# A change to a kernel

A Trainium2 kernel in raw Bass. Each change is traced through the code before it is run; then its result is given, and at the end why.

## The inputs

From the reference program:

~~~python
kernel_name = 'mk_conv_attn_hybrid_d2_conv_nchw96_2a633c'
~~~

The reference program's inputs, by name, type and shape:

~~~text
x: float32 [32, 96, 56, 56]
L0_conv_w1: float32 [576, 96, 1, 1]
L0_conv_g1: float32 [576]
L0_conv_b1: float32 [576]
L0_conv_w2: float32 [576, 1, 3, 3]
L0_conv_g2: float32 [576]
L0_conv_b2: float32 [576]
L0_conv_w3: float32 [96, 576, 1, 1]
L0_conv_g3: float32 [96]
L0_conv_b3: float32 [96]
L1_attn_w1: float32 [192, 96]
L1_attn_bn1_gamma: float32 [192]
L1_attn_bn1_beta: float32 [192]
L1_attn_bn1_mean: float32 [192]
L1_attn_bn1_var: float32 [192]
L1_attn_r: float32 [192, 192]
L1_attn_i: float32 [192, 192]
L1_attn_rb: float32 [192]
L1_attn_ib: float32 [192]
L1_attn_w2: float32 [96, 192]
L1_attn_bn2_gamma: float32 [96]
L1_attn_bn2_beta: float32 [96]
L1_attn_bn2_mean: float32 [96]
L1_attn_bn2_var: float32 [96]
L1_ffn_W1: float32 [384, 96]
L1_ffn_b1: float32 [384]
L1_ffn_W2: float32 [96, 384]
L1_ffn_b2: float32 [96]
~~~

## The kernel

This version passes the check below. Parts that the changes do not touch are left out, as marked.

~~~python
from contextlib import ExitStack
import numpy as np
import concourse.bass as bass
from concourse import mybir
ALU = mybir.AluOpType
ACT = mybir.ActivationFunctionType
AX = mybir.AxisListType
F32 = mybir.dt.float32
F16 = mybir.dt.float16
F8 = mybir.dt.float8e5
C = 96
PL = 576
GRP = 5
W = 56
TOK = W * W
PW = W + 2
ROWS = 8
CH = ROWS * W
# ... lines 19 to 22 left out
KH = W // 2 + 1
KP = 32
NJ = W // 2
TP = 2 * W
EPS = 1e-5
UN = PL // 64
SL = W // 2 + 1
QS = 7
QN = QS * W
NQ = TOK // QN
CS = 9
CN = CS * W
NP4 = NJ // 4
def wait_count(eng, sem, value):
    if isinstance(value, int) and value <= 0:
        return
    eng.wait_ge(sem, value)
def tables():
    n1, p2 = np.divmod(np.arange(TP), 2)
    k1 = np.arange(KH)
    t1 = np.zeros((TP, NJ, 2, 2, KP))
    t4 = np.zeros((2, 2, KP, NJ, W, 2))
    half = np.where((k1 == 0) | (k1 == KH - 1), 0.5, 1.0)[:, None]
    for j in range(NJ):
        for b in range(2):
# ... lines 48 to 52 left out
            n = 56 * np.arange(W) + 2 * j + b
# ... lines 54 to 56 left out
    k2 = np.arange(W)
    n2 = 2 * np.arange(NJ)[None, :] + np.arange(2)[:, None]
    th = 2 * np.pi * ((n2[:, :, None] * k2) % W) / W
    co, si = np.cos(th) / W, np.sin(th) / W
    g2 = np.zeros((2, 2, NJ, 2, W))
    g2[:, 0, :, 0], g2[:, 0, :, 1] = co, -si
    g2[:, 1, :, 0], g2[:, 1, :, 1] = si, co
    g3 = np.zeros((2, W, 2, 2, NJ))
# ... lines 65 to 72 left out
    return {
        "t1": t1.transpose(0, 1, 4, 2, 3).reshape(TP, NJ * 128).astype(f), "t4": t4.transpose(2, 0, 1, 3, 4, 5).reshape(128, NJ * TP).astype(f),
        "g2": g2.reshape(TP, TP).astype(f), "g3": g3.reshape(TP, TP).astype(f),
# ... lines 76 to 78 left out
def build(nc, x4, cw1, g1, b1, cw2, g2, b2, cw3, g3, b3, aw1, bn1g, bn1b, bn1m, bn1v, ar, ai, arb, aib,
# ... lines 80 to 91 left out
    with keep:
        def sb(name, shape, dt=F32, ctx=keep):
            return ctx.enter_context(nc.sbuf_tensor(name, shape, dt))
# ... lines 95 to 102 left out
        diag = sb("diag", [128, 2, 6])
# ... lines 104 to 122 left out
        def bn_finish(dve, link, mean, var, gamma, beta, al, out_s, out_b, tmp, s_var, s_std, base):
            link(nc.vector.tensor_scalar(tmp[0], var, al, al, ALU.mult, ALU.mult))
            nc.vector.tensor_scalar(tmp[0], tmp[0], EPS, None, ALU.add).then_inc(s_var, 1)
            dve.wait_ge(s_std, base + 1)
            link(nc.vector.reciprocal(tmp[1], tmp[0]))
            link(nc.vector.tensor_tensor(tmp[1], tmp[1], gamma, ALU.mult))
            link(nc.vector.tensor_scalar(out_s, tmp[1], al, None, ALU.mult))
            link(nc.vector.tensor_tensor(tmp[1], mean, out_s, ALU.mult))
            link(nc.vector.tensor_tensor(out_b, beta, tmp[1], ALU.subtract))
        st = ExitStack()
        with st:
# ... lines 134 to 194 left out
            for k, v in enumerate((ar, ai)):
                loads.append((diag[:, 0, k:k + 1], bass.AP(v.tensor, v.offset, [[H + 1, 128], [1, 1]])))
                for q in range(2):
                    loads.append((diag[64 * q:64 * q + 64, 1, k:k + 1],
                                  bass.AP(v.tensor, v.offset + 128 * (H + 1), [[H + 1, 64], [1, 1]])))
            for k, v in enumerate((arb, aib)):
                loads.append((diag[:, 0, 2 + k:3 + k], col(v)[0:128, :]))
                for q in range(2):
                    loads.append((diag[64 * q:64 * q + 64, 1, 2 + k:3 + k], col(v)[128:H, :]))
# ... lines 204 to 246 left out
            def _(dve):
# ... lines 248 to 259 left out
                for k, n in enumerate((C * PL, 9 * PL, C * PL)):
                    f = n // C
                    dve.wait_ge(s_abs, k + 1)
                    nc.vector.tensor_reduce(rows[:, 0:1], flat_abs[:, 0:f], AX.X, ALU.add).then_inc(s_rows, 1)
                    dve.wait_ge(s_tot, 2 * k + 1)
                    link(nc.vector.tensor_scalar(thr[:, k, 0:1], ps[0][:, 0:1], 1.0 / n, 0.7, ALU.mult, ALU.mult))
                    link(nc.vector.tensor_scalar(thr[:, k, 1:2], thr[:, k, 0:1], -1.0, None, ALU.mult))
                    link(nc.vector.tensor_scalar(flat_m[:, 0:f], flat_abs[:, 0:f], thr[0:C, k, 0:1], None, ALU.is_gt))
                    link(nc.vector.tensor_reduce(rows[:, 1:2], flat_m[:, 0:f], AX.X, ALU.add))
                    link(nc.vector.tensor_tensor(flat_m[:, 0:f], flat_m[:, 0:f], flat_abs[:, 0:f], ALU.mult))
                    nc.vector.tensor_reduce(rows[:, 2:3], flat_m[:, 0:f], AX.X, ALU.add).then_inc(s_rows, 1)
# ... lines 271 to 273 left out
                    link(nc.vector.tensor_tensor(alpha[:, k:k + 1], ps[1][:, 1:2], low[:, 1:2], ALU.mult))
                def ternary(dst, src, p, n, k):
                    link(nc.vector.tensor_scalar(low[0:p, 0:n], src, thr[0:p, k, 1:2], None, ALU.is_lt))
                    link(nc.vector.scalar_tensor_tensor(out=dst, in0=src, scalar=thr[0:p, k, 0:1], in1=low[0:p, 0:n],
                                                        op0=ALU.is_gt, op1=ALU.subtract))
# ... lines 279 to 284 left out
                nc.vector.tensor_scalar(abn[:, :, 3:4], abn[:, :, 3:4], EPS, None, ALU.add).then_inc(s_var, 1)
                dve.wait_ge(s_std, 1)
                for h in range(2):
                    g, b, m, v = (abn[:, h, k:k + 1] for k in range(4))
                    link(nc.vector.reciprocal(asc[:, 0, :], v))
                    link(nc.vector.tensor_tensor(asc[:, 1, :], asc[:, 0, :], g, ALU.mult))
                    link(nc.vector.tensor_scalar(aw1n[:, h, 0:C], aw1n[:, h, 0:C], asc[:, 1, :], None, ALU.mult))
                    link(nc.vector.tensor_reduce(asc[:, 2, :], aw1n[:, h, 0:C], AX.X, ALU.add))
                    link(nc.vector.tensor_scalar(asc[:, 2, :], asc[:, 2, :], 1.0 / C, None, ALU.mult))
                    link(nc.vector.tensor_scalar(aw1n[:, h, 0:C], aw1n[:, h, 0:C], asc[:, 2, :], None, ALU.subtract))
                    link(nc.vector.tensor_tensor(asc[:, 2, :], m, asc[:, 1, :], ALU.mult))
                    link(nc.vector.tensor_tensor(aw1n[:, h, C:C + 1], b, asc[:, 2, :], ALU.subtract))
                nc.vector.tensor_scalar(abn2[:, 3:4], abn2[:, 3:4], EPS, None, ALU.add).then_inc(s_var, 1)
# ... lines 298 to 300 left out
                link(nc.vector.tensor_tensor(asc[:, 1, :], asc[:, 0, :], g, ALU.mult))
                link(nc.vector.tensor_scalar(aw2n[:, :], aw2n[:, :], asc[:, 1, :], None, ALU.mult))
                link(nc.vector.tensor_tensor(asc[:, 2, :], m, asc[:, 1, :], ALU.mult))
                link(nc.vector.tensor_tensor(w2shift[:, :], b, asc[:, 2, :], ALU.subtract))
# ... lines 305 to 318 left out
                for k in range(2):
                    link(nc.vector.tensor_scalar(diag[:, :, 4 + k:5 + k], diag[:, :, 1 - k:2 - k], -1.0, None, ALU.mult))
        st = ExitStack()
        with st:
            xa = sb("xa", [C, 2, TOK], ctx=st)
            xT = sb("xT", [TP, 2, 4, C + 1], ctx=st)
# ... lines 325 to 329 left out
            tps = [st.enter_context(nc.psum_tensor(f"tps{k}", [TP, 4, 128], F32)) for k in range(2)]
# ... lines 331 to 355 left out
            def gram_tensor(pe, i):
                for m in range(2):
                    for g in range(NG + 1):
                        n = i * (2 * NG) + NG * m
                        if g < NG:
# ... lines 361 to 363 left out
                            for k in range(4):
                                at = (4 * g + k) * TP
                                ins = nc.tensor.transpose(tps[g % 2][:, k, 0:C], xa[:, m, at:at + TP], ident[0:C, 0:C])
# ... lines 367 to 391 left out
            def gram_scalar(act, i):
                for m in range(2):
                    for g in range(NG):
# ... lines 395 to 397 left out
                        nc.scalar.activation(xT[:, g % 2, :, 0:C], tps[g % 2][:, :, 0:C], ACT.Copy).then_inc(copied, 1)
# ... lines 399 to 406 left out
            def gram_vector(dve, i):
                for m in range(2):
                    dve.wait_ge(xt_used, i * (2 * NG) + NG * (m + 1))
                    dve.wait_ge(added, i * 2 + m)
                    nc.vector.tensor_tensor(gacc[:, :], gacc[:, :], gps[m][:, 0:C + 1], ALU.add).then_inc(added, 1)
            @block.vector
            def _(dve):
# ... lines 414 to 423 left out
                nc.vector.tensor_tensor(gacc[:, :], gacc[:, :], gps[0][:, 0:C + 1], ALU.add).then_inc(added, 1)
                dve.wait_ge(xt_used, 2 * NG)
                dve.wait_ge(added, 1)
                nc.vector.tensor_tensor(gacc[:, :], gacc[:, :], gps[1][:, 0:C + 1], ALU.add).then_inc(added, 1)
                for i in range(1, NP):
                    gram_vector(dve, i)
                for k, (a, n) in enumerate(((0, 512), (512, 64))):
                    dve.wait_ge(s_y, k + 1)
                    link(nc.vector.tensor_tensor(prod[:, a:a + n], t1e[:, a:a + n], yps[k][0:C, 0:n], ALU.mult))
# ... lines 433 to 437 left out
                link(nc.vector.tensor_scalar(mean, yps[0][:, 0:UN], 1.0 / COUNT, None, ALU.mult))
                link(nc.vector.tensor_scalar(var, yps[0][:, UN:2 * UN], 1.0 / COUNT, None, ALU.mult))
                link(nc.vector.tensor_tensor(gtmp[0][:, :], mean, mean, ALU.mult))
                link(nc.vector.tensor_tensor(var, var, gtmp[0][:, :], ALU.subtract))
# ... lines 442 to 444 left out
                for e in range(2):
                    link(nc.vector.tensor_scalar(s1m[:, e, :, :], s1[:, :, :], lane[:, 33 - e:34 - e], None, ALU.mult))
        st = ExitStack()
        with st:
            xin = sb("xin", [C, 2, TOK], ctx=st)
            xhi = sb("xhi", [C, 2, W, W], F16, ctx=st)
            xlo = sb("xlo", [C, 2, W, W], F16, ctx=st)
# ... lines 452 to 519 left out
            def conv1_tensor(pe, i, v):
# ... lines 521 to 525 left out
                for k in range(4):
                    for part in (xhi, xlo):
                        for q in range(4):
# ... lines 529 to 532 left out
                            else:
                                rows = slice(1 - y, W - y, W - 2)
                            cols = CN if k < 3 else 2 * W
# ... lines 536 to 539 left out
            def depthwise(pe, i, v):
# ... lines 541 to 544 left out
                for r in range(2):
# ... lines 546 to 548 left out
                    for part in (hhi, hlo):
                        for da in range(2):
                            for dx in range(3):
                                for g in range(2):
                                    half = slice(64 * g, 64 * g + 64)
                                    for j in range(2):
                                        a0 = QS * (2 * r + j) + da
                                        ins = nc.tensor.matmul(
                                            dw[64 * j:64 * j + 64, r, g, 0:QN],
                                            taps[half, u, da, dx, :, :].rearrange("p y c -> p (y c)"),
                                            part[half, s, a0:a0 + QS, dx:dx + W], start=(k == 0), stop=(k == 11))
# ... lines 560 to 587 left out
            def xhi_scalar(act, j, m, c):
# ... lines 589 to 591 left out
                nc.scalar.activation(to, xin[:, m, c * CH:c * CH + CH], ACT.Copy).then_inc(xhi_ready, 1)
            def xlo_pool(pool, j, m, c):
# ... lines 594 to 596 left out
                nc.gpsimd.tensor_tensor(to, xin[:, m, c * CH:c * CH + CH], hi, ALU.subtract).then_inc(xlo_ready, 1)
            def copy_first(act, i, v):
# ... lines 599 to 602 left out
                nc.scalar.activation(z2[:, v % 3, :, 0, :], dw[:, 0, :, 0:QN], ACT.Copy).then_inc(za_done, 1)
            def conv_scalar(act, i, before, more):
                for v in range(NV):
# ... lines 606 to 609 left out
                    src = c1[:, 0:3, 0:CN].rearrange("p k (a b) -> p k a b", b=W)
                    to = h32[:, s, 1:1 + 3 * CS, 1:1 + W].rearrange("p (k a) b -> p k a b", k=3)
                    nc.scalar.activation(to, src, ACT.Relu, bias=s1[:, 1, u:u + 1], scale=s1[:, 0, u:u + 1]
                                         ).then_inc(h_ready, 1)
                    act.wait_ge(c1_full, n * 4 + 4)
                    for e in range(2):
                        nc.scalar.activation(h32[:, s, (SL - 1) * e, 1:1 + W], c1[:, 3, W * e:W * e + W], ACT.Relu,
                                             bias=s1m[:, e, 1, u:u + 1], scale=s1m[:, e, 0, u:u + 1]
# ... lines 618 to 638 left out
            def conv_pool(pool, i, more):
                for v in range(NV):
# ... lines 641 to 647 left out
                    nc.gpsimd.tensor_tensor(to, h, hi, ALU.subtract).then_inc(lo_ready, 1)
# ... lines 649 to 679 left out
            def _(dve):
# ... lines 681 to 689 left out
                link(nc.vector.tensor_scalar(wv[:, 0, 0, :, :], w[:, :, 0, :], even, None, ALU.mult))
                link(nc.vector.tensor_scalar(wv[:, 0, 1, :, :], w[:, :, 0, :], odd, None, ALU.mult))
                link(nc.vector.tensor_scalar(wv[:, 1, 0, :, :], w[:, :, 2, :], even, None, ALU.mult))
                link(nc.vector.tensor_scalar(wv[:, 1, 1, :, :], w[:, :, 2, :], odd, None, ALU.mult))
                link(nc.vector.scalar_tensor_tensor(out=wv[:, 0, 0, :, :], in0=w[:, :, 1, :], scalar=odd,
                                                    in1=wv[:, 0, 0, :, :], op0=ALU.mult, op1=ALU.add))
                link(nc.vector.scalar_tensor_tensor(out=wv[:, 1, 1, :, :], in0=w[:, :, 1, :], scalar=even,
                                                    in1=wv[:, 1, 1, :, :], op0=ALU.mult, op1=ALU.add))
                one = lane[:, 0:32].unsqueeze(1).broadcast_to([128, UN * 3, 32])
                for da in range(2):
                    for y in range(2):
                        to = taps[:, :, da, :, y, :]
                        v = wv[:, da, y, :, :].unsqueeze(3).broadcast_to([128, UN, 3, 32])
                        nc.vector.tensor_tensor(to, one.rearrange("p (u x) c -> p u x c", u=UN), v,
                                                ALU.mult).then_inc(s_taps, 1)
# ... lines 705 to 717 left out
                link(nc.vector.tensor_tensor(sq, m, m, ALU.mult))
                nc.vector.tensor_tensor(e, e, sq, ALU.add).then_inc(s_mix, 1)
                dve.wait_ge(s_mixed, 1)
                link(nc.vector.tensor_scalar(mvt[:, :, :].rearrange("p t k -> p (t k)"), c1[:, 0, 0:2 * GRP], 0.25,
                                             None, ALU.mult))
                link(nc.vector.tensor_tensor(gtmp[0][:, :], mvt[:, :, 0], mvt[:, :, 0], ALU.mult))
                link(nc.vector.tensor_tensor(gtmp[0][:, :], mvt[:, :, 1], gtmp[0][:, :], ALU.subtract))
# ... lines 725 to 728 left out
        with st:
# ... lines 730 to 777 left out
            def project_scalar(act, i):
                for q in range(4):
                    for m in range(2):
                        act.wait_ge(ldm[q][m], i * 16 + 16)
                        for t in (2, 3, 0, 1):
                            v = z2m[:, q, 4 * m + t, :]
                            nc.scalar.activation(v, v, ACT.Relu, bias=s2[:, 1, t:t + 1], scale=s2[:, 0, t:t + 1]
                                                 ).then_inc(h2_ready, 1)
                    v = z2m[:, q, 8, :]
                    nc.scalar.activation(v, v, ACT.Relu, bias=s2[:, 1, 4:5], scale=s2[:, 0, 4:5]).then_inc(h2_ready, 1)
# ... lines 788 to 798 left out
            def _(pool):
                for n in range(4 * NP):
                    for m in range(2):
# ... lines 802 to 804 left out
                        nc.gpsimd.tensor_tensor(lo, h32, hi, ALU.subtract).then_inc(lo_ready, 1)
# ... lines 806 to 841 left out
            def project_vector(dve, i):
                for c in range(NQ):
# ... lines 844 to 846 left out
                    for m in range(2):
                        n = (i * NQ + c) * 2 + m + 1
                        bank = pps[(2 * c + m) % 8]
                        dve.wait_ge(p_full, n)
                        if c % 4 == 0 and m == 0:
                            wait_count(dve, stz[h], i * 32)
                        to = z3[:, h, m, c % 2, :].rearrange("p (a b) -> p a b", b=W)[:, o:o + 2 * QS - 1:2, :]
                        nc.vector.tensor_copy(to, bank[:, 0:QN].rearrange("p (a b) -> p a b", b=W)
                                              ).then_inc(z3_ready, 1)
                        nc.vector.bn_stats(stats[:, i, m, c * 6:c * 6 + 6], bank[:, 0:QN]).then_inc(s_stat, 1)
            @block.vector
            def _(dve):
                chain = [0]
                def link(ins):
                    chain[0] += 1
                    ins.then_inc(s_ch, 1)
                    dve.wait_ge(s_ch, chain[0])
                nc.vector.tensor_copy(w3h[:, :, :], w3T[:, 2:4, :]).then_inc(w3_ready, 1)
                for m in range(2):
                    split_vector(dve, 0, m)
                for i in range(NP):
                    project_vector(dve, i)
                dve.wait_ge(s_stat, NB * NQ)
                link(nc.vector.bn_aggr(mv[:, :], stats[:, :, :, :]))
                bn_finish(dve, link, mv[:, 0:1], mv[:, 1:2], bnp3[:, 0:1], bnp3[:, 1:2], alpha[0:C, 2:3],
                          s3[0:C, 0, :], s3[0:C, 1, :], (gtmp[0][:, :], gtmp[1][:, :]), s_var, s_std, 0)
        early.close()
        st = ExitStack()
        with st:
            tokens_stage(nc, st, NB, x, out, z3_d, t_d, a_d, c_d, t1_d, t4_d, g2_d, g3_d, mean_w, s3, w1a, w2p, w2q,
                         w2shift, diag, fq1, fq2, fqb1, fqb2, epsc)
NT = 2000
LAGS = 5
PLACES = {'load_in': (0, 143, 286, 429, 571, 714, 863),
 'act_bn3': (305, 464, 576, 733, 861, 1027, 1160),
 'pool_y': (325, 483, 595, 752, 880, 1046, 1179),
 'store_t': (1247,),
 'act_square1': (1674, 1957),
 'mean1': (1904, 2033),
 'square1': (1924, 2048),
 'act_mean1': (1946, 2066),
 'dve_var1': (1990, 2193),
 'act_std1': (2022, 2220),
 'row1': (2046, 2236),
 'w1': (2206, 2254, 2305, 2384, 2531, 2661, 2745, 2816, 2941, 2994, 3114, 3211, 3281, 3344),
 'dve_rstd1': (2233, 2279, 2326, 2404, 2626, 2686, 2772, 2894, 2962, 3019, 3149, 3236, 3302, 3366),
 'act_h': (2239, 2285, 2331, 2444, 2632, 2700, 2783, 2900, 2967, 3044, 3188, 3249, 3319, 3403),
 'stage1': (2270, 2400, 2547, 2599, 2761, 2832, 2888, 3010, 3142, 3227, 3297, 3360, 3435, 3531),
 'act_a': (2296, 2456, 2583, 2621, 2795, 2853, 2911, 3057, 3201, 3261, 3332, 3416, 3513, 3553),
 'store_a': (2469, 2634, 2883, 3070, 3274, 3429, 3566),
 'load_b': (3677, 3692, 3901, 4187),
# ... lines 898 to 903 stand in the diff
 'dve_wz': (4532, 4761, 4913, 5114, 5448, 5614, 5711, 5826),
 'stage3': (4584, 4780, 4979, 5167, 5498, 5628, 5736, 5840),
 'dve_c': (4675, 4802, 5055, 5241, 5546, 5653, 5795, 5862),
 'store_c': (4816, 5257, 5667, 5878),
 'load_d': (4916, 5472, 5766, 6038),
 'load_t': (5342, 5408, 5578, 5602, 5826, 5867, 6091),
 'stage4': (6191, 6239, 6291, 6369, 6421, 6516, 6568),
 'dve_residual': (6221, 6268, 6313, 6392, 6470, 6547, 6633),
 'act_square2': (6409, 6651),
 'mean2': (6439, 6680),
 'square2': (6458, 6695),
 'act_mean2': (6485, 6716),
 'dve_var2': (6511, 6779),
 'act_std2': (6537, 6810),
 'dve_rstd2': (6561, 6829),
 'spread_mean': (6798, 7195, 7481, 7755),
 'spread_rstd': (6961, 7248, 7552, 7798),
 'dve_centre': (6815, 6901, 7211, 7225, 7514, 7528, 7777),
 'dve_norm': (7025, 7041, 7276, 7290, 7567, 7581, 7813),
 'mlp1': (7060, 7066, 7112, 7134, 7140, 7163, 7318, 7324, 7381, 7387, 7433, 7456, 7611, 7617, 7646, 7653, 7708, 7714,
          7830, 7836, 7859),
 'act_h16': (7070, 7082, 7122, 7144, 7155, 7181, 7346, 7370, 7396, 7429, 7443, 7467, 7622, 7632, 7657, 7668, 7719,
             7730, 7840, 7851, 7869),
 'dve_bias1': (7086, 7096, 7156, 7165, 7173, 7203, 7362, 7384, 7417, 7462, 7471, 7481, 7636, 7646, 7671, 7683, 7733,
               7744, 7854, 7867, 7883),
 'dve_relu1': (7181, 7254, 7428, 7492, 7691, 7755, 7895),
 'mlp2': (7267, 7330, 7462, 7517, 7720, 7780, 7947),
 'act_o': (7289, 7358, 7485, 7539, 7743, 7802, 7993),
 'dve_bias2': (7308, 7374, 7542, 7561, 7791, 7832, 8020),
 'pool_out': (7317, 7382, 7551, 7577, 7800, 7841, 8029),
 'store_out': (8104,)}
def tokens_stage(nc, st, NB, x, out, z3_d, t_d, a_d, c_d, t1_d, t4_d, g2_d, g3_d, mean_w, s3, w1a, w2p, w2q, w2shift,
                 diag, fq1, fq2, fqb1, fqb2, epsc):
    def sb(name, shape, dt=F32):
        return st.enter_context(nc.sbuf_tensor(name, shape, dt))
    def sem(name):
        return st.enter_context(nc.semaphore(name))
    t1c = sb("t1c", [TP, NJ, 128])
    t4c = sb("t4c", [128, NJ, TP])
    g2c = sb("g2c", [TP, TP])
    g3c = sb("g3c", [TP, TP])
    row1 = sb("row1", [128, C])
    zin = sb("zin", [C, 3, CH])
    xin = sb("x_tok", [C, 3, CH])
    y = sb("y", [C + 1, 2, NJ, W, 2])
    sq = sb("sq", [C, 4, CH])
    m2a = sb("m2a", [128, CH])
    va = sb("va", [128, CH])
    rt = sb("rt", [TP, 2, 2, 1])
    h = sb("h", [TP, 2, 2 * H])
    a = sb("a", [128, 2, 4, H])
# ... lines 955 to 960 stand in the diff
    cc = sb("cc", [TP, 2, 8, C])
    d = sb("d", [128, NJ, C])
    tb = sb("tb", [C, TOK])
    m2b = sb("m2b", [128, CH])
    mrow = sb("mrow", [128, 2, CH])
    rrow = sb("rrow", [128, 2, CH])
    xc = sb("xc", [C, 2, CH])
    yq = sb("yq", [C, NCH, CH], F8)
    h16 = sb("h16", [128, 2, MT, CH], F16)
    hq = sb("hq", [128, 2, MT, CH], F8)
    o16 = sb("o16", [C, 4, CH], F16)
    onat = sb("onat", [C, W, W])
    WB, SB, X, CB, OB, L0, L1 = [
        st.enter_context(nc.psum_tensor(f"bank_{k}", [128, n, 512], F32))
        for k, n in (("w1", 1), ("s1", 1), ("x", 2), ("c", 1), ("o", 1), ("l0", 1), ("l1", 1))]
    LL = (L0, L1)
    xs = X[:, :, :].rearrange("p a (s c) -> p (a s) c", c=128)
    s_const, s_init, s_settled = sem("tables_loaded"), sem("constants_set"), sem("settled")
    ld_in = [sem(f"loaded_in{k}") for k in range(3)]
    bn3_done, y_done, st_t = sem("bn3_done"), sem("y_done"), sem("t_stored")
    sq1_done, sum1_full, m1_done, var1_done, max1_done, std1_done, ld_row = (
        sem(k) for k in ("ln1_squared", "ln1_sums", "ln1_mean2", "ln1_var", "ln1_var_max", "ln1_std", "ln1_row"))
    w1_full, rt_done, h_done, s1_full, a_done = (
        sem(k) for k in ("w1_done", "rstd_tokens", "h_done", "stage1_done", "a_copied"))
    st_a = [sem(f"a_stored{k}") for k in range(NP4)]
    ld_b = [sem(f"loaded_b{k}") for k in range(4)]
    x_full, ace_done, s0_done, sd_done, s1p_done, d1_done, r_done, z_done = (
        sem(k) for k in ("spectrum", "spectrum_scaled", "sum_real", "diff_real", "sum_imag", "diff_imag", "relu_plus",
                         "z_done"))
    w2_full, wz_done, s3_full, c_done = (sem(k) for k in ("w2_done", "wz_copied", "stage3_done", "c_copied"))
    st_c = [sem(f"c_stored{k}") for k in range(2)]
    ld_d, ld_t, ld_t6 = sem("loaded_d"), sem("loaded_t"), sem("loaded_t_last")
    s4_full, t2_done = sem("stage4_done"), sem("t2_done")
    sq2_done, sum2_full, mr_done, m2_done, var2_done, max2_done, std2_done, rs_done = (
        sem(k) for k in ("ln2_squared", "ln2_sums", "ln2_mean", "ln2_mean2", "ln2_var", "ln2_var_max", "ln2_std",
                         "ln2_rstd"))
    bm_full, xc_done, br_full, yq_done = (sem(k) for k in ("mean_spread", "centred", "rstd_spread", "normed"))
    f1_full, h16_done, hb_done, hq_done, f2_full, o_done, ob_done, out_done, st_out = (
        sem(k) for k in ("mlp1_done", "mlp1_copied", "mlp1_biased", "mlp1_quantised", "mlp2_done", "mlp2_copied",
                         "mlp2_biased", "out_done", "out_stored"))
    block = st.enter_context(nc.Block())
    NG = NJ // 2
    XG = ((0, 0, 8), (1, 0, 8), (0, 8, 8), (0, 16, 8), (1, 8, 7), (0, 24, 5))
    K_OF = ((0, 8), (8, 8), (16, 8), (24, 5))
    at = PLACES
    def here(s, name, live):
        return [(at[name].index(s + NT * lag), lag) for lag in range(len(live))
                if live[lag] and s + NT * lag in at[name]]
    def exists(image):
        return not isinstance(image, int) or image < NB
    def chunks_of(r):
# ... lines 1012 to 1017 left out
        for tau in range(NB + LAGS - 1):
# ... lines 1019 to 1035 left out
    def load_b(sp, f, k):
# ... lines 1037 to 1041 left out
        k0, n = K_OF[k]
        src = a_d[f, 4 * k0:4 * (k0 + n)].rearrange("(k q) j c -> (q j) k c", q=4)
        sp.dma_start(bt[:, k0:k0 + n, :], src).then_inc(ld_b[k], 16)
# ... lines 1045 to 1111 left out
        ins.then_inc(sum1_full, 1)
    def mean2_tensor(pe, b, r):
        if r == 1:
            pe.wait_ge(var2_done, b * 2 + 1)
            pe.wait_ge(mr_done, b * 2 + 1)
        elif exists(b + 2):
            pe.wait_ge(var1_done, (b + 2) * 2 + 2)
        else:
            wait_count(pe, h16_done, b * NCH * MT)
        pe.wait_ge(t2_done, b * NCH + min(4 * r + 4, NCH))
        for q, c in enumerate(chunks_of(r)):
            nc.tensor.matmul(L0[32 * q:32 * q + 32, 0, 0:CH], mean_w[:, 0:32], tb[:, c * CH:c * CH + CH],
                             start=True, stop=True)
    def square2_tensor(pe, b, r):
        pe.wait_ge(sq2_done, b * 2 + r + 1)
        for q, c in enumerate(chunks_of(r)):
            ins = nc.tensor.matmul(L1[32 * q:32 * q + 32, 0, 0:CH], mean_w[:, 0:32], sq[:, q, :], start=True, stop=True)
        ins.then_inc(sum2_full, 1)
    def spread_tensor(pe, b, p, rows, full):
        for c in pair_of(p):
            r, q = c // 4, c % 4
            ins = nc.tensor.matmul(LL[c % 2][0:C, 0, 0:CH], row1[32 * q:32 * q + 1, :], rows[32 * q:32 * q + 1, r, :],
                                   start=True, stop=True)
            ins.then_inc(full, 1)
    def spread_mean_tensor(pe, b, p):
        if p == 0:
            pe.wait_ge(var2_done, b * 2 + 2)
            pe.wait_ge(mr_done, b * 2 + 2)
        else:
            pe.wait_ge(h16_done, (b * NCH + 2 * p) * MT)
        pe.wait_ge(mr_done, b * 2 + p // 2 + 1)
        settled(pe)
        spread_tensor(pe, b, p, mrow, bm_full)
    def spread_rstd_tensor(pe, b, p):
        pe.wait_ge(rs_done, b * 2 + p // 2 + 1)
        pe.wait_ge(xc_done, b * NCH + min(2 * p + 2, NCH))
        settled(pe)
        spread_tensor(pe, b, p, rrow, br_full)
    def mlp1_tensor(pe, b, k):
        c, q = divmod(k, MT)
        if q == 0 and c % 2 == 0:
            pe.wait_ge(yq_done, b * NCH + min(c + 2, NCH))
        elif k % (2 * MT) >= 2:
            pe.wait_ge(h16_done, b * NCH * MT + k - 1)
        settled(pe)
        nc.tensor.matmul(LL[k % 2][:, 0, 0:CH], fq1[:, 128 * q:128 * q + 128], yq[:, c, :],
                         start=True, stop=True).then_inc(f1_full, 1)
    def spectrum_tensor(pe, m, g):
        wide, k0, n = XG[g]
        if wide:
            for k in ((0, 1), (2, 3))[k0 // 8]:
# ... lines 1163 to 1169 stand in the diff
                    k1 = min(2 * (k0 + s) + e, KH - 1)
                    ins = nc.tensor.matmul(xs[64 * e:64 * e + 64, s, 0:TP], bt[:, k1, 128:192], g2c[:, :],
                                           start=True, stop=True)
            else:
                ins = nc.tensor.matmul(xs[:, s, 0:TP], bt[:, k0 + s, 0:128], g2c[:, :], start=True, stop=True)
        ins.then_inc(x_full, 1)
    def w2_tensor(pe, m, u):
        pe.wait_ge(z_done, m * 12 + 2 * (2, 2, 3, 3, 5, 5, 6, 6)[u])
        wait_count(pe, c_done, m * 8 + u)
        for j, k1 in enumerate(ks_of(u)):
            o, e = CB[0:TP, 0, j * C:j * C + C], k1 % 2
            nc.tensor.matmul(o, zp[:, k1 // 8 % 2, k1 % 8, :], w2p[:, :], start=True, stop=False)
            ins = nc.tensor.matmul(o, zq[:, k1 // 2 % 8, :], w2q[:, e * C:e * C + C], start=False, stop=True)
        ins.then_inc(w2_full, 1)
    def stage3_tensor(pe, m, u):
        w = len(ks_of(u)) * C
        pe.wait_ge(wz_done, m * 8 + u + 1)
        nc.tensor.matmul(CB[0:TP, 0, 0:w], g3c[:, :], wz[:, u % 2, 0:w], start=True, stop=True).then_inc(s3_full, 1)
    def stage4_tensor(pe, b, c):
        if c == 0:
            pe.wait_ge(ld_d, b * 64 + 64)
            wait_count(pe, o_done, b * NCH)
        else:
            pe.wait_ge(t2_done, b * NCH + c)
        for k in range(4):
            j = 4 * c + k
            ins = nc.tensor.matmul(OB[0:C, 0, k * TP:k * TP + TP], d[:, j, :], t4c[:, j, :], start=True, stop=True)
        ins.then_inc(s4_full, 1)
    def mlp2_tensor(pe, b, c):
        if c == 0:
            pe.wait_ge(t2_done, b * NCH + NCH)
        else:
            pe.wait_ge(o_done, b * NCH + c)
        pe.wait_ge(hq_done, b * NCH + c + 1)
        settled(pe)
        for q in range(MT):
            ins = nc.tensor.matmul(OB[0:C, 0, 0:CH], fq2[:, q, :], hq[:, c % 2, q, :], start=(q == 0),
                                   stop=(q == MT - 1))
        ins.then_inc(f2_full, 1)
    def w1_tensor(pe, f, par, g):
        if g in (0, 8):
            pe.wait_ge(ld_row, f * 16 * NCH + (64 if g == 0 else 112))
        wait_count(pe, h_done, (f * NG + g) * 2)
        for e in range(2):
            ins = nc.tensor.matmul(WB[0:TP, 0, e * (H + 1):(e + 1) * (H + 1)],
                                   y[:, par, 2 * g + e, :, :].rearrange("p a b -> p (a b)"), w1a[:, :],
                                   start=True, stop=True)
        ins.then_inc(w1_full, 1)
    def stage1_tensor(pe, f, g):
        pe.wait_ge(h_done, (f * NG + g + 1) * 2)
        wait_count(pe, a_done, f * NG + g)
        for e in range(2):
            ins = nc.tensor.matmul(SB[:, 0, e * H:e * H + H], t1c[:, 2 * g + e, :], h[:, g % 2, e * H:e * H + H],
                                   start=True, stop=True)
        ins.then_inc(s1_full, 1)
    def tensor_turn(pe, tau, par, live):
        for s in range(NT):
            for p, lag in here(s, "spread_mean", live):
                spread_mean_tensor(pe, tau - lag, p)
            for p, lag in here(s, "spread_rstd", live):
                spread_rstd_tensor(pe, tau - lag, p)
            for k, lag in here(s, "mlp1", live):
                mlp1_tensor(pe, tau - lag, k)
            for g, lag in here(s, "spectrum", live):
                spectrum_tensor(pe, tau - lag, g)
            for c, lag in here(s, "stage4", live):
                stage4_tensor(pe, tau - lag, c)
            for r, lag in here(s, "mean1", live):
                mean1_tensor(pe, tau - lag, (par + lag) % 2, r)
            for r, lag in here(s, "square1", live):
                square1_tensor(pe, tau - lag, r)
            for r, lag in here(s, "mean2", live):
                mean2_tensor(pe, tau - lag, r)
            for r, lag in here(s, "square2", live):
                square2_tensor(pe, tau - lag, r)
            for c, lag in here(s, "mlp2", live):
                mlp2_tensor(pe, tau - lag, c)
            for u, lag in here(s, "w2", live):
                w2_tensor(pe, tau - lag, u)
            for u, lag in here(s, "stage3", live):
                stage3_tensor(pe, tau - lag, u)
            for g, lag in here(s, "stage1", live):
                stage1_tensor(pe, tau - lag, g)
            for g, lag in here(s, "w1", live):
                w1_tensor(pe, tau - lag, (par + lag) % 2, g)
    @block.tensor
    def _(pe):
        pe.wait_ge(s_const, 64)
        pe.wait_ge(s_init, 2)
        turns(pe, tensor_turn)
    def scaled_scalar(act, m, g):
        wide, k0, n = XG[g]
        re = xs[:, 0:n, 0:W]
        act.wait_ge(x_full, m * 6 + g + 1)
        wait_count(act, z_done, (m * 6 + g - 1) * 2)
        nc.scalar.activation(dm_t[:, g % 2, 0, 0:n, :], re, ACT.Identity, bias=diag[:, wide, 2:3],
# ... lines 1266 to 1271 stand in the diff
        act.wait_ge(s1p_done, m * 6 + g + 1)
        v = sp_t[:, g % 2, :, 0:n, :]
        nc.scalar.activation(v, v, ACT.Relu).then_inc(r_done, 1)
    def h16_scalar(act, b, k):
        c, q = divmod(k, MT)
        act.wait_ge(f1_full, b * NCH * MT + k + 1)
        if q == 0:
            wait_count(act, hq_done, b * NCH + c - (0 if c == 0 else 1))
        nc.scalar.activation(h16[:, c % 2, q, :], LL[k % 2][:, 0, 0:CH], ACT.Copy).then_inc(h16_done, 1)
    def o16_scalar(act, b, c):
        act.wait_ge(f2_full, b * NCH + c + 1)
        wait_count(act, out_done, b * NCH + c - min(c, 3))
        nc.scalar.activation(o16[:, c % 4, :], OB[0:C, 0, 0:CH], ACT.Copy).then_inc(o_done, 1)
    def std1_scalar(act, f, r):
        w = 32 * len(chunks_of(r))
        act.wait_ge(max1_done, f * 2 + r + 1)
        nc.scalar.activation(va[0:w, :], va[0:w, :], ACT.Sqrt, bias=epsc[0:w, :]).then_inc(std1_done, 1)
    def std2_scalar(act, b, r):
        w = 32 * len(chunks_of(r))
        act.wait_ge(max2_done, b * 2 + r + 1)
        nc.scalar.activation(rrow[0:w, r, :], rrow[0:w, r, :], ACT.Sqrt, bias=epsc[0:w, :]).then_inc(std2_done, 1)
    def squares1_scalar(act, f, par, r):
        cs = chunks_of(r)
        act.wait_ge(y_done, f * NCH + NCH)
        wait_count(act, sum1_full, f * 2 + r)
        if r == 0:
            wait_count(act, sum2_full, (f - 2) * 2)
        rows = y[0:C, par, 4 * cs[0]:4 * cs[-1] + 4, :, :].rearrange("p j a b -> p (j a b)")
        to = sq[:, 0:len(cs), :].rearrange("p q c -> p (q c)")
        nc.scalar.activation(to, rows, ACT.Square).then_inc(sq1_done, 1)
    def squares2_scalar(act, b, r):
        cs = chunks_of(r)
        act.wait_ge(t2_done, b * NCH + cs[-1] + 1)
        if r == 1:
            act.wait_ge(sum2_full, b * 2 + 1)
        elif exists(b + 2):
            act.wait_ge(sum1_full, (b + 2) * 2 + 2)
        else:
            wait_count(act, sum2_full, b * 2)
        to = sq[:, 0:len(cs), :].rearrange("p q c -> p (q c)")
        nc.scalar.activation(to, tb[:, cs[0] * CH:(cs[-1] + 1) * CH], ACT.Square).then_inc(sq2_done, 1)
    def mean1_scalar(act, f, r):
        w = 32 * len(chunks_of(r))
        act.wait_ge(sum1_full, f * 2 + r + 1)
        wait_count(act, var1_done, f * 2 + r)
        nc.scalar.activation(m2a[0:w, :], L0[0:w, 0, 0:CH], ACT.Square).then_inc(m1_done, 1)
    def mean2_scalar(act, b, r):
        w = 32 * len(chunks_of(r))
        act.wait_ge(sum2_full, b * 2 + r + 1)
        wait_count(act, bm_full, b * NCH)
        nc.scalar.activation(mrow[0:w, r, :], L0[0:w, 0, 0:CH], ACT.Copy).then_inc(mr_done, 1)
        wait_count(act, var2_done, b * 2 + r)
        nc.scalar.activation(m2b[0:w, :], L0[0:w, 0, 0:CH], ACT.Square).then_inc(m2_done, 1)
    def a_scalar(act, f, par, g):
# ... lines 1326 to 1331 left out
                wait_count(act, st_a[p + 5], f * 16)
        k = g % 2 * 2
        nc.scalar.activation(a[:, (par + p) % 2, k:k + 2, :],
                             SB[:, 0, 0:2 * H].rearrange("p (b c) -> p b c", b=2), ACT.Copy).then_inc(a_done, 1)
    def h_scalar(act, f, g):
        act.wait_ge(rt_done, f * NG + g + 1)
        wait_count(act, s1_full, f * NG + g - 1)
        for e in range(2):
            nc.scalar.activation(h[:, g % 2, e * H:e * H + H], WB[0:TP, 0, e * (H + 1):e * (H + 1) + H], ACT.Relu,
                                 scale=rt[:, g % 2, e, :]).then_inc(h_done, 1)
    def bn3_scalar(act, n, c):
        k, per = c % 3, 3 if c % 3 == 0 else 2
        act.wait_ge(ld_in[k], (n * per + c // 3 + 1) * 32)
        nc.scalar.activation(zin[:, k, :], zin[:, k, :], ACT.Identity, bias=s3[0:C, 1, :],
                             scale=s3[0:C, 0, :]).then_inc(bn3_done, 1)
    def scalar_turn(act, tau, par, live):
        for s in range(NT):
            for r, lag in here(s, "act_std1", live):
                std1_scalar(act, tau - lag, r)
            for r, lag in here(s, "act_std2", live):
                std2_scalar(act, tau - lag, r)
            for c, lag in here(s, "act_o", live):
                o16_scalar(act, tau - lag, c)
            for k, lag in here(s, "act_h16", live):
                h16_scalar(act, tau - lag, k)
            for r, lag in here(s, "act_square1", live):
                squares1_scalar(act, tau - lag, (par + lag) % 2, r)
            for g, lag in here(s, "act_scaled", live):
                scaled_scalar(act, tau - lag, g)
            for g, lag in here(s, "act_relu", live):
                relu_scalar(act, tau - lag, g)
            for g, lag in here(s, "act_a", live):
                a_scalar(act, tau - lag, (par + lag) % 2, g)
            for g, lag in here(s, "act_h", live):
                h_scalar(act, tau - lag, g)
            for r, lag in here(s, "act_mean1", live):
                mean1_scalar(act, tau - lag, r)
            for r, lag in here(s, "act_mean2", live):
                mean2_scalar(act, tau - lag, r)
            for r, lag in here(s, "act_square2", live):
                squares2_scalar(act, tau - lag, r)
            for c, lag in here(s, "act_bn3", live):
                bn3_scalar(act, tau - lag, c)
    @block.scalar
    def _(act):
        turns(act, scalar_turn)
    def prep_pool(pool, n, par, c):
        pool.wait_ge(bn3_done, n * NCH + c + 1)
        if c == 0:
            wait_count(pool, w1_full, (n - 1) * NG)
            wait_count(pool, st_t, (n - 1) * 16)
# ... lines 1383 to 1388 stand in the diff
            wait_count(pool, st_out, b * 16)
        to = onat[:, :, 8 * c:8 * c + 8].rearrange("p a (j b) -> p j a b", b=2)
        v, o = (q.rearrange("p (j a b) -> p j a b", j=4, b=2) for q in (tb[:, c * CH:c * CH + CH], o16[:, c % 4, :]))
        nc.gpsimd.tensor_tensor(to, v, o, ALU.add).then_inc(out_done, 1)
    def pool_turn(pool, tau, par, live):
# ... lines 1394 to 1399 stand in the diff
    def _(pool):
# ... lines 1401 to 1415 stand in the diff
        dve.wait_ge(d1_done, m * 6 + g + 1)
        dve.wait_ge(sd_done, m * 6 + g + 1)
        wait_count(dve, w2_full, m * 8 - 8 + (6, 8, 8, 10, 12, 12)[g])
        to = zq if wide else zp[:, k0 // 8 % 2, :, :]
        for k, op in ((0, ALU.add), (1, ALU.subtract)):
            nc.vector.scalar_tensor_tensor(out=to[:, 0:n, W * k:W * k + W], in0=dm_t[:, g % 2, k, 0:n, :], scalar=0.0,
                                           in1=sp_t[:, g % 2, k, 0:n, :], op0=ALU.max, op1=op).then_inc(z_done, 1)
    def var_vector(dve, v, m2, w, var_done, max_done, count):
        nc.vector.tensor_tensor(v, L1[0:w, 0, 0:CH], m2[0:w, :], ALU.subtract).then_inc(var_done, 1)
        dve.wait_ge(var_done, count)
        nc.vector.tensor_scalar(v, v, 0.0, None, ALU.max).then_inc(max_done, 1)
    def bias1_vector(dve, b, k):
        c, q = divmod(k, MT)
        dve.wait_ge(h16_done, b * NCH * MT + k + 1)
        v = h16[:, c % 2, q, :]
        nc.vector.tensor_scalar(v, v, fqb1[:, q:q + 1], None, ALU.add).then_inc(hb_done, 1)
    def relu1_vector(dve, b, c):
        n = b * NCH + c
        dve.wait_ge(hb_done, n * MT + MT)
        wait_count(dve, f2_full, n - (0 if c == 0 else 1))
        settled(dve)
        nc.vector.tensor_scalar(hq[:, c % 2, :, :], h16[:, c % 2, :, :], 0.0, None, ALU.max,
                                saturate=False).then_inc(hq_done, 1)
    def bias2_vector(dve, b, c):
        v = o16[:, c % 4, :]
        dve.wait_ge(o_done, b * NCH + c + 1)
        nc.vector.tensor_scalar(v, v, fqb2[:, :], None, ALU.add).then_inc(ob_done, 1)
    def rstd1_vector(dve, f, g):
        dve.wait_ge(w1_full, f * NG + g + 1)
        wait_count(dve, h_done, (f * NG + g - 1) * 2)
        stds = WB[0:TP, 0, 0:2 * (H + 1)].rearrange("p (b c) -> p b c", b=2)[:, :, H:H + 1]
        nc.vector.reciprocal(rt[:, g % 2, :, :], stds).then_inc(rt_done, 1)
    def centre_vector(dve, b, c):
        dve.wait_ge(bm_full, b * NCH + c + 1)
        wait_count(dve, yq_done, b * NCH + c - 1)
        nc.vector.tensor_tensor(xc[:, c % 2, :], tb[:, c * CH:c * CH + CH], LL[c % 2][0:C, 0, 0:CH],
                                ALU.subtract).then_inc(xc_done, 1)
    def norm_vector(dve, b, c):
        dve.wait_ge(br_full, b * NCH + c + 1)
        dve.wait_ge(xc_done, b * NCH + c + 1)
        if c < 2:
            wait_count(dve, f1_full, b * NCH * MT)
        settled(dve)
        nc.vector.tensor_tensor(yq[:, c, :], xc[:, c % 2, :], LL[c % 2][0:C, 0, 0:CH], ALU.mult,
                                saturate=False).then_inc(yq_done, 1)
    def residual_vector(dve, b, c):
        if c == 0:
            dve.wait_ge(ld_t, (b + 1) * 16 * (NCH - 1))
        elif c == NCH - 1:
            dve.wait_ge(ld_t6, (b + 1) * 16)
        dve.wait_ge(s4_full, b * NCH + c + 1)
        v = tb[:, c * CH:c * CH + CH]
        nc.vector.scalar_tensor_tensor(out=v, in0=OB[0:C, 0, 0:CH], scalar=w2shift[:, :], in1=v, op0=ALU.add,
                                       op1=ALU.add).then_inc(t2_done, 1)
# ... lines 1470 to 1483 left out
    def wz_vector(dve, m, u):
# ... lines 1485 to 1487 left out
        nc.vector.tensor_copy(wz[:, u % 2, 0:w], CB[0:TP, 0, 0:w]).then_inc(wz_done, 1)
    def cc_vector(dve, m, u):
# ... lines 1490 to 1493 left out
        k0 = u % 2 * 4
        nc.vector.tensor_copy(cc[:, k % 2, k0:k0 + n4, :],
                              CB[0:TP, 0, 0:n4 * C].rearrange("p (k c) -> p k c", k=n4)).then_inc(c_done, 1)
# ... lines 1497 to 1552 left out
~~~

## The check

Each version is built for the chip and then run in the instruction-level simulator with its race detector on. The run must end, and the outputs must be finite and agree with the reference within bounds. A version can fail by a data race, a semaphore race, a deadlock, NaN or inf, wrong values, a read of memory that it has not written, or a refusal by the build. The simulator fills memory that was never written with NaN and refuses most reads of bytes that still belong to an earlier tile.

## Change 1, to the kernel above

~~~diff
--- before.py
+++ after.py
@@ -898,6 +898,7 @@
  'spectrum': (3861, 3995, 4323, 4618, 4907, 5029),
  'act_scaled': (3910, 4039, 4372, 4679, 4947, 5091),
  'dve_real': (3935, 4127, 4412, 4705, 4969, 5312),
+ 'pool_imag': (3929, 4060, 4400, 4700, 4960, 5110),
  'act_relu': (4002, 4174, 4506, 4752, 5011, 5379),
  'dve_fold': (4027, 4238, 4646, 4926, 5125, 5398),
  'w2': (4475, 4707, 4851, 5070, 5391, 5570, 5667, 5811),
@@ -955,6 +956,7 @@
     bt = sb("bt", [TP, KH, H])
     sp_t = sb("s_plus", [128, 2, 2, 8, W])
     dm_t = sb("d_minus", [128, 2, 2, 8, W])
+    im_t = sb("imag_scaled", [128, 2, 8, W])
     zp = sb("zp", [128, 2, 8, TP])
     zq = sb("zq", [128, 8, TP])
     wz = sb("wz", [TP, 2, 4 * C])
@@ -1163,7 +1165,8 @@
                 pe.wait_ge(ld_b[k], m * 16 + 16)
         else:
             pe.wait_ge(ld_b[k0 // 8], m * 16 + 16)
-        wait_count(pe, sd_done, m * 6 + g)
+        wait_count(pe, ace_done, (m * 6 + g) * 3)
+        wait_count(pe, d1_done, m * 6 + g)
         for s in range(n):
             if wide:
                 for e in range(2):
@@ -1266,6 +1269,8 @@
                              scale=diag[:, wide, 0:1]).then_inc(ace_done, 1)
         nc.scalar.activation(dm_t[:, g % 2, 1, 0:n, :], re, ACT.Identity, bias=diag[:, wide, 3:4],
                              scale=diag[:, wide, 1:2]).then_inc(ace_done, 1)
+        nc.scalar.activation(im_t[:, g % 2, 0:n, :], xs[:, 0:n, W:TP], ACT.Copy,
+                             scale=diag[:, wide, 0:1]).then_inc(ace_done, 1)
     def relu_scalar(act, m, g):
         wide, k0, n = XG[g]
         act.wait_ge(s0_done, m * 6 + g + 1)
@@ -1383,6 +1388,13 @@
         to = y[0:C, par, :, ROWS * c:ROWS * c + ROWS, :].rearrange("p j a b -> p a j b")
         v, xv = (q[:, c % 3, :].rearrange("p (a j b) -> p a j b", a=ROWS, b=2) for q in (zin, xin))
         nc.gpsimd.tensor_tensor(to, v, xv, ALU.add).then_inc(y_done, 1)
+    def imag_pool(pool, m, g):
+        wide, k0, n = XG[g]
+        pool.wait_ge(ace_done, (m * 6 + g) * 3 + 3)
+        wait_count(pool, z_done, (m * 6 + g - 1) * 2)
+        v, im = dm_t[:, g % 2, 1, 0:n, :], im_t[:, g % 2, 0:n, :]
+        nc.gpsimd.tensor_tensor(sp_t[:, g % 2, 1, 0:n, :], v, im, ALU.add).then_inc(s1p_done, 1)
+        nc.gpsimd.tensor_tensor(v, v, im, ALU.subtract).then_inc(sd_done, 1)
     def out_pool(pool, b, c):
         pool.wait_ge(ob_done, b * NCH + c + 1)
         if c == 0:
@@ -1394,6 +1406,8 @@
         for s in range(NT):
             for c, lag in here(s, "pool_y", live):
                 prep_pool(pool, tau - lag, (par + lag) % 2, c)
+            for g, lag in here(s, "pool_imag", live):
+                imag_pool(pool, tau - lag, g)
             for c, lag in here(s, "pool_out", live):
                 out_pool(pool, tau - lag, c)
     @block.gpsimd
@@ -1401,15 +1415,14 @@
         turns(pool, pool_turn)
     def real_vector(dve, m, g):
         wide, k0, n = XG[g]
-        dve.wait_ge(ace_done, (m * 6 + g + 1) * 2)
+        dve.wait_ge(ace_done, (m * 6 + g) * 3 + 1)
         wait_count(dve, z_done, (m * 6 + g - 1) * 2)
         im = xs[:, 0:n, W:TP]
-        for k, plus, sums, diffs in ((0, 1, s0_done, d1_done), (1, 0, s1p_done, sd_done)):
-            v = dm_t[:, g % 2, k, 0:n, :]
-            nc.vector.scalar_tensor_tensor(out=sp_t[:, g % 2, k, 0:n, :], in0=im, scalar=diag[:, wide, plus:plus + 1],
-                                           in1=v, op0=ALU.mult, op1=ALU.add).then_inc(sums, 1)
-            nc.vector.scalar_tensor_tensor(out=v, in0=im, scalar=diag[:, wide, 4 + k:5 + k], in1=v, op0=ALU.mult,
-                                           op1=ALU.add).then_inc(diffs, 1)
+        v = dm_t[:, g % 2, 0, 0:n, :]
+        nc.vector.scalar_tensor_tensor(out=sp_t[:, g % 2, 0, 0:n, :], in0=im, scalar=diag[:, wide, 1:2], in1=v,
+                                       op0=ALU.mult, op1=ALU.add).then_inc(s0_done, 1)
+        nc.vector.scalar_tensor_tensor(out=v, in0=im, scalar=diag[:, wide, 4:5], in1=v, op0=ALU.mult,
+                                       op1=ALU.add).then_inc(d1_done, 1)
     def fold_vector(dve, m, g):
         wide, k0, n = XG[g]
         dve.wait_ge(r_done, m * 6 + g + 1)
~~~

### Trace

1. Hunks in order.
- `PLACES` gains `'pool_imag'`, six slots 3929 to 5110.
- New SBUF tensor `im_t` [128, 2, 8, W], fp32.
- `spectrum_tensor` (writes PSUM `X` through `xs`): the wait on `sd_done` is replaced by `ace_done >= (m*6+g)*3` and `d1_done >= m*6+g`.
- `scaled_scalar`: a third activation copies `xs[:, 0:n, W:TP]` times `diag[:, wide, 0:1]` into `im_t`, so `ace_done` rises 3 per group.
- New `imag_pool`: waits on `ace_done` and `z_done`, writes `sp_t[..,1]` (`s1p_done`), then `dm_t[..,1]` in place (`sd_done`).
- `pool_turn` calls `imag_pool`.
- `real_vector`: waits `ace_done >= (m*6+g)*3+1` and keeps only the k = 0 pair (`s0_done`, `d1_done`).

2. Space and operands. `im_t` takes 2·8·56·4 = 3584 bytes per partition, a small growth. Both Pool instructions touch only SBUF (`dm_t`, `im_t`, `sp_t`), which GpSimd may access. ScalarE may read PSUM. Is `ACT.Copy` with a per-partition pointer as `scale` accepted? The Trainium skill, page "ScalarE activation tables: per-element evaluation and per-set limits", says Copy gets its own operand handling in the compiler back end. It also says scale may be a pointer whichever table is read. It does not state what that handling refuses. No refusal follows from the printed lines, so this stays an open possibility only.

3. Values. Let n' = m·6+g. The old k = 1 pair computed `sp_t[1] = im*diag[0] + dm[1]` and `dm[1] = im*diag[5] + dm[1]`. From `diag[:, :, 4 + k:5 + k] = -diag[:, :, 1 - k:2 - k]`, diag[5] = −diag[0]. The new code has im_t = im·diag[0], so `v + im` and `v - im` give the same values. The k = 0 pair uses diag[1] and diag[4], exactly as before. The arithmetic is unchanged.

4. Who writes `im_t` before it is read? The third activation does, over `0:n` of slot g%2. The Pool waits `ace_done >= 3n'+3`: 3 for n' = 0, 6 for n' = 1, 18 for n' = 5, 21 for n' = 6. Only ScalarE increments it, three times per group, so that value requires all three activations of the group. Written and read ranges match. Slot reuse: ScalarE at n' waits `z_done >= (n'-1)*2`, which is the fold of group n'−2. That fold waited `sd_done >= n'-1`, which follows the last Pool read of that slot. Closed.

5. VectorE against ScalarE on `X`. The old wait `(m*6+g+1)*2` held `real_vector` until every ScalarE read of `xs` for the group had completed. The new wait is 3n'+1: 1 for n' = 0, 4 for n' = 1, 10 for n' = 3, 16 for n' = 5. It is met when only the first activation has finished. At that moment ScalarE still has two instructions to run, with no wait printed between them. The second reads `re = xs[:, 0:n, 0:W]` and the third reads `xs[:, 0:n, W:TP]`. VectorE's two instructions read `im = xs[:, 0:n, W:TP]`.

6. Which banks? `X` is [128, 2, 512] fp32 and `xs` cuts it into 8 slots of 128 columns, slots 0–3 in the first bank and 4–7 in the second. Group sizes n are 8, 8, 8, 8, 7, 5, so every group spans both banks on all 128 partitions, for both engines. Does another VectorE wait cover ScalarE's second and third reads? `wait_count(dve, z_done, (n'-1)*2)` is skipped for n' = 0 and 1. Later it concerns VectorE's own fold of group n'−2, which says nothing of ScalarE's work on group n'. `PLACES` orders instructions within one engine only: 'act_scaled' 3910 and 'dve_real' 3935 sit on different queues. The Trainium skill, page "PSUM — Partial Sum Buffer", states that ScalarE and VectorE on one bank and quadrant at once collide. This includes read against read and disjoint columns, and the readers then mostly get wrong data. The two streams are unordered, starting with m = 0, g = 0. This is a PSUM bank conflict.

7. TensorE overwrite of `X`. The spectrum matmuls of group n' wait `ace_done >= 3n'`, meaning all ScalarE reads of group n'−1 are done. They also wait `d1_done >= n'`, VectorE's last read of `xs` for that group. Dropping `sd_done` loses nothing here, since the Pool never reads `X`. For n' = 1 the values are 3 and 1, and for n' = 0 both waits are skipped. This write is ordered.

8. The two Pool instructions. The first reads `v`, the second overwrites `v` in place, with no wait between. Both cover the same 128 partitions at the same offsets. The Trainium skill, page "GPSIMD Engine Reference", warns that consecutive Pool instructions are no barrier between cores, but the hazard it names is reading partitions another core wrote. Here each core keeps to its own 16 partitions and starts the next instruction after finishing its share. The second instruction does not read `sp_t`. No fault follows on the chip.

9. Consumers and halves. `relu_scalar` waits `s0_done` and `s1p_done >= n'+1`, covering both halves of `sp_t` from their two producers. `fold_vector` waits `r_done`, `d1_done` and `sd_done >= n'+1`. Each semaphore still has one incrementing engine and one increment per group. VectorE writes `dm_t[..,0]` after the first activation, while ScalarE and the Pool work on `dm_t[..,1]`, so the bytes are disjoint. The Pool's write of `sp_t[..,1]` waits for the fold of n'−2 through `z_done`. The counts agree.

10. Deadlock. Is each thing the Pool waits for placed earlier on the common time axis? pool_imag against act_scaled: 3929 > 3910, 4060 > 4039, 4400 > 4372, 4700 > 4679, 4960 > 4947, 5110 > 5091. Against the fold of g−2: 4400 > 4027, 4700 > 4238, 4960 > 4646, 5110 > 4926, and for g = 0, 1 the previous image's folds sit at 5125−2000 and 5398−2000. Its consumers come later: act_relu 4002, 4174, 4506, 4752, 5011, 5379, and dve_fold after those. The spectrum of g waits for dve_real of g−1: 3995 > 3935, 4323 > 4127, 4618 > 4412, 4907 > 4705, 5029 > 4969, and for g = 0, 3861 > 5312−2000. The largest lag, 5110 // 2000 = 2, is under `LAGS = 5`. The body of `turns` is left out. Every printed wait points backwards, so no cycle forms.

11. Weighing. Values, counts, slot reuse and the wait graph close. A refusal of Copy with a pointer scale would come first, at build, but nothing printed establishes it. The fault of steps 5 and 6 follows from the printed lines: no semaphore orders ScalarE's second and third reads of `X` against VectorE's reads of the same two banks at m = 0, g = 0. The forecast is a data race, reported as a PSUM bank conflict at the first spectrum group.

Verdict before the run: it fails with a data race (chance of passing: 17 in 100).

### Result

The version failed with a data race.

~~~text
PsumBankConflict: PSUM bank conflict (core 0): DVE READ(bank_x) and the earlier Activation READ(bank_x) both use PSUM bank 2, partitions 0-31, and nothing orders them: the earlier instruction is Activation instruction #2250 and engine DVE is only synchronized with Activation instructions through #2248.
Prior Instruction I-77032 : ACT Activation out=[dt.float32@imag_scaled_set:[[896, 128], [1, 448]]] in=[dt.float32@bank_x_set+56:[[1024, 128], [128, 8], [1, 56]], 0, dt.float32@diag_set:[[12, 128], [1, 1]], 0] func=ActivationFunctionType.Copy  update:S[spectrum_scaled]++1
Current Instruction I-87006 : DVE TensorScalarPtr wait:S[spectrum_scaled]>=1 out=[dt.float32@s_plus_set:[[1792, 128], [1, 448]]] in=[dt.float32@bank_x_set+56:[[1024, 128], [128, 8], [1, 56]], dt.float32@diag_set+1:[[12, 128], [1, 1]], dt.float32@d_minus_set:[[1792, 128], [1, 448]]] op0=AluOpType.mult reverse0=False op1=AluOpType.add reverse1=False apply_transpose=False is_tensor_scalar_addr=False is_scalar_tensor_tensor=True is_tensor_tensor_scan=False negate_second_output=False  update:S[sum_real]++1
~~~

## Trying a fix

Steps 5 and 6 found it: `I-87006` waits only for `spectrum_scaled` >= 1 (Activation #2248), so Activation #2250, the `im_t` copy `I-77032`, is unordered in PSUM bank 2. The repair must count all three reads, also covering the second. No other printed wait has the slip.

~~~diff
--- before.py
+++ after.py
@@ -1416,5 +1416,5 @@
     def real_vector(dve, m, g):
         wide, k0, n = XG[g]
-        dve.wait_ge(ace_done, (m * 6 + g) * 3 + 1)
+        dve.wait_ge(ace_done, (m * 6 + g) * 3 + 3)
         wait_count(dve, z_done, (m * 6 + g - 1) * 2)
         im = xs[:, 0:n, W:TP]
~~~

The wait becomes 3 for the first group and 18 for g = 5, so every ScalarE read of `X` precedes VectorE's. ScalarE never waits for `real_vector` of the same group, and 'dve_real' stands after 'act_scaled' in all six slots, so no cycle appears. The Pool work keeps its own waits and no space is added. The remaining risk is a second fault hidden in the Pool's in-place pair or in left-out lines, which weighs little. Chance of passing: 90 in 100.

The patched version passed the check.

The pass confirms that counting all three activations orders ScalarE's reads of `X` before VectorE's; the patched version was not run on a chip. It cures the fault and gives up only VectorE's overlap with the second and third activations, so the Pool work stays. The forecast's "ScalarE never waits for `real_vector` of the same group" is false: `relu_scalar` waits `s0_done` at `m * 6 + g + 1`. Its slots follow 'dve_real', so no cycle forms.

## Why change 1 failed

The deciding rule comes from the Trainium skill, page "PSUM — Partial Sum Buffer": two engines on one bank and quadrant at once collide, reads against reads included. Before the change, `(m * 6 + g + 1) * 2` covered both activations of the group.

A chip would be harmed when the reads overlap: that page reports an error status and mostly wrong read data. This was not run on a chip.

The trace in hindsight. Steps 5 and 6 decided it, and both hold for the reported pair.

The two runs settle two points. `ACT.Copy` with a pointer scale (step 2) built and ran. The unwaited Pool pair (step 8) stands unchanged in the patched version, so the checker accepts it, which settles nothing about the chip.

Step 4 used the wait of `fold_vector` on `sd_done`, as printed in the kernel. Step 10 rested on the left-out body of `turns` and said so. The patched version keeps the same placement and ends.

To carry over. When a change lowers or renumbers a wait on a semaphore that several instructions increment, list every PSUM read and write that the producing engine may still have pending at the new value. If the waiting engine then touches the same bank and quadrant as one of them, even only to read, this wait or another must order the two.
